# A change to a kernel

A Trainium2 kernel in raw Bass. Each change is traced through the code before it is run; then its result is given, and at the end why.

## The inputs

The reference program's inputs, by name, type and shape:

~~~text
x: float32 [12500, 64]
src: int32 [400000]
dst: int32 [400000]
edge_attr_64: float32 [400000, 64]
edge_type_8: int32 [400000]
node_type_4: int32 [12500]
L0_gnn_W1: float32 [128, 64]
L0_gnn_b1: float32 [64]
L0_gnn_W2: float32 [64, 64]
L0_gnn_b2: float32 [64]
L1_gnn_u: float32 [128, 64]
L1_gnn_W1: float32 [192, 64]
L1_gnn_b1: float32 [64]
L1_gnn_W2: float32 [64, 64]
L1_gnn_b2: float32 [64]
L2_gnn_W_gc: float32 [64, 3]
L2_gnn_b_gc: float32 [1, 3]
L2_gnn_W_lin: float32 [64, 64]
L2_gnn_b_lin: float32 [64]
L3_gnn_Wk: float32 [4, 64, 64]
L3_gnn_Wq: float32 [4, 64, 64]
L3_gnn_Wv: float32 [4, 64, 64]
L3_gnn_Wa: float32 [4, 64, 64]
L3_gnn_rel_att: float32 [4, 8, 16, 16]
L3_gnn_rel_msg: float32 [4, 8, 16, 16]
L3_gnn_rel_pri: float32 [4, 8]
~~~

## The kernel

This version passes the check below. Parts that the changes do not touch are left out, as marked.

~~~python
from contextlib import ExitStack
import concourse.bass as bass
from concourse import mybir
P = 128
SUB = 5
KS = 5
COLS = SUB * KS
F = 64
NB = 7
H, HD, ET, NTY = 4, 16, 8, 4
HR = HD + 1
ROW3 = H * (HR + 1)
# ... lines 13 to 26 left out
AX = mybir.AxisListType.X
def spread(ap, n):
    return ap.unsqueeze(len(ap.shape)).broadcast_to([*ap.shape, n])
def spread_mid(ap, n):
    return ap.unsqueeze(1).broadcast_to([ap.shape[0], n, ap.shape[1]])
def rows(table, index):
    return bass.IndirectOffsetOnAxis(ap=index, axis=0)
class Link:
    def __init__(self, eng, sem, base):
        self.eng, self.sem, self.base, self.n = eng, sem, base, 0
    def __call__(self, ins):
        ins.then_inc(self.sem, 1)
        self.n += 1
        self.eng.wait_ge(self.sem, self.base + self.n)
def gnn_program(nc, x, src, dst, attr, etype, ntype, w, out):
    N, E = x.shape[0], src.shape[0]
    J = E // P
# ... lines 44 to 47 left out
    NT = -(-N // P)
    NP = NT * P
    NBAT = NT // NB
    LAST = N - (NT - 1) * P
    assert E == P * SUB * CL and T * KS == CL and T % 2 == 1 and NT % NB == 0 and NBAT % 2 == 0 and NBAT >= 4
    NPAIR = T * PER
    assert NPAIR >= CL + NT - 1 and E == CL * NC
    def scratch(name, shape, dt=F32):
        return nc.dram_tensor(name, shape, dt, kind="Internal").ap()
    starts_d = scratch("start_rows", (E, F))
# ... lines 58 to 69 stand in the diff
        return d.rearrange("(t p) f -> p t f", p=P)
    with ExitStack() as ctx, ExitStack() as ctx_a, ExitStack() as ctx_e, ExitStack() as ctx_b, ExitStack() as ctx_p, ExitStack() as ctx_0, ExitStack() as ctx_1, ExitStack() as ctx_2:
        def sb(name, shape, dt=F32, stack=ctx):
            return stack.enter_context(nc.sbuf_tensor(name, shape, dt))
        def sem(name):
            return ctx.enter_context(nc.semaphore(name))
        pair = [ctx.enter_context(nc.psum_tensor(f"pair{i}", [P, 1024], F32)) for i in range(2)]
        bank = [ctx.enter_context(nc.psum_tensor(f"bank{i}", [P, 512], F32)) for i in range(4)]
        x_sb = sb("x_sb", [P, NT + NB, F])
        side = sb("side", [P, NT, F])
# ... lines 80 to 93 left out
        eps_c = sb("eps_c", [P, 1])
        far_c = sb("far_c", [P, 1])
        deg = sb("deg", [P, NT])
        dmask = sb("dmask", [P, NT])
        rdeg = sb("rdeg", [P, NT])
        start_x = sb("start_x", [P, NT], I32)
        end_x = sb("end_x", [P, NT], I32)
# ... lines 101 to 126 left out
        pri = sb("pri", [F, H, ET])
        cnt = sb("cnt", [P, NT])
        lo_of = sb("lo_of", [P, NPAIR])
        pair_i = sb("pair_i", [1, 2, NPAIR], I32)
        A = ctx_a
        s_hb = sb("s_hb", [P, SUB, CL + KS], BF16, A)
        d_hi = sb("d_hi", [P, SUB, CL + KS], U8, A)
        d_lo = sb("d_lo", [P, SUB, CL + KS], U8, A)
        zeros = sb("zeros", [P, COLS * F], F32, A)
        at = [sb(f"at{i}", [P, SUB, KS, KEY], F32, A) for i in range(2)]
        st_sh = [sb(f"st_sh{i}", [P, SUB, KS], BF16, A) for i in range(2)]
        st_dh = [sb(f"st_dh{i}", [P, SUB, KS], BF16, A) for i in range(2)]
# ... lines 139 to 144 stand in the diff
        ends_i = sb("ends_i", [P, NT], I32, A)
        jj = sb("jj", [P, NPAIR], I32, A)
        endT = sb("endT", [NT, 1], F32, A)
        words = side[:].rearrange("p t f -> p (t f)")
# ... lines 149 to 161 left out
        joins_i = sb("joins_i", [1, 2, NC], I32, A)
        joins = sb("joins", [1, 2, NC], F32, A)
        rat = sb("rat", [F, ET, F], F32, A)
        xst = sb("xst", [P, NB, F], F32, A)
        bst = [sb(f"bst{i}", [P, NB, F], F32, A) for i in range(2)]
        xTs = [sb(f"xTs{i}", [F, NB, P], F32, A) for i in range(2)]
        oh_s = [sb(f"oh_s{i}", [P, SUB, NT], BF16, A) for i in range(2)]
        oh_lo = [sb(f"oh_lo{i}", [P, SUB, P], BF16, A) for i in range(2)]
        oh_hi = [sb(f"oh_hi{i}", [P, SUB, NT], BF16, A) for i in range(2)]
# ... lines 171 to 188 left out
        hc = sb("hc", [P, SUB, H * HR])
        sm = sb("sm", [P, 8, NB])
        s4 = sb("s4", [P, 6, NB, H])
# ... lines 192 to 194 left out
        run_sb = [sb(f"run_sb{i}", [P, SUB, KS * ROW3], F32, EDG) for i in range(2)]
# ... lines 196 to 202 left out
        wm = [sb(f"wm{i}", [P, SUB, H, HR], F32, EDG) for i in range(2)]
        ta = sb("ta", [P, SUB, H, HR], F32, EDG)
        EDG.close()
        r1 = sb("r1", [P, NT, ROW3])
        ya = [sb(f"ya{i}", [P, NB, F]) for i in range(3)]
        yb = [sb(f"yb{i}", [P, NB, F]) for i in range(3)]
        sq = sb("sq", [P, NB, F])
        cT = sb("cT", [P, NB, P])
        N0 = ctx_0
        tailT = sb("tailT", [P, 2, NC], F32, N0)
        fullT = sb("fullT", [P, 2, NC], F32, N0)
# ... lines 214 to 219 stand in the diff
        N2 = ctx_2
        xm = [sb(f"xm{i}", [P, NB, NTY, F], F32, N2) for i in range(2)]
        xmT = [sb(f"xmT{i}", [P, NTY // 2, P], F32, N2) for i in range(2)]
        kvT = [sb(f"kvT{i}", [P, P], F32, N2) for i in range(2)]
        trow = [sb(f"trow{i}", [P, ET, 2 * F], F32, N2) for i in range(2)]
        N2.close()
        sel = sb("sel", [P, NB, NTY, F])
        src_in = sem("sources_in")
        ids_in, w_in, x_in, oob_in = sem("ids_in"), sem("w_in"), sem("x_in"), sem("joins_in")
        pre, prep_m, wprep2, prep_x = sem("pre"), sem("prep_m"), sem("wprep2"), sem("parts_done")
        cst_c = sem("cst_c")
        cst_p, cst_v, zeroed, prep, wprep = sem("cst_p"), sem("cst_v"), sem("zeroed"), sem("prep"), sem("wprep")
        e0_z = sem("starts_zeroed")
        l_st, l_tr, l_ev, l_mm, l_a, l_b, l_ao = [sem("l_" + n) for n in
                                                 ("staged", "tr", "ev", "mm", "a", "b", "a_out")]
        l_out = [sem(f"l_b_out{i}") for i in range(2)]
        a_st, a_col, a_cnt, a_sum, a_base, a_init, a_oh, a_od, a_pos, a_prod, a_adv, a_red, a_idx, a_hist, a_pre, a_done = [
            sem("a_" + n) for n in ("staged", "key_column", "counted", "totals", "base", "start", "onehot", "onehot_dst",
                                    "ranks", "prod", "advance", "hist_step", "index", "hist", "prefix", "indices")]
        a_tab, a_end, a_ctm = sem("a_pair_tables"), sem("a_ends"), sem("a_count_sums")
# ... lines 240 to 246 stand in the diff
        c_t1, c_s, c_st = sem("c_keep"), sem("c_run"), sem("c_staged")
        d_q, d_pr, d_ar, d_mp, d_m, d_dm, d_ex, d_wm, d_ta, d_acc, d_st = [
            sem("d_" + n) for n in ("side", "prod", "score", "open", "max", "diff", "exp", "wmsg",
                                    "decay", "acc", "staged")]
        g_in = [sem(f"gat_in{i}") for i in range(KS)]
        e_in = [sem(f"side_in{i}") for i in range(2)]
        r_out = [sem(f"run_out{i}") for i in range(2)]
# ... lines 254 to 259 stand in the diff
        n_out = {c: sem(f"n{c}_out") for c in "12"}
        tp1, tp2, tp4, tq = sem("t_xT"), sem("t_proj"), sem("t_prod"), sem("t_queries")
        ta1, ta2, ta3, tv = sem("t_xT_sb"), sem("t_kvT_sb"), sem("t_rows"), sem("t_masked")
        t_o = [sem(f"t_out{i}") for i in range(2)]
        ch_pre, ch_k = sem("ch_pre"), sem("ch_k")
        ch_n = {c: sem(f"ch_n{c}") for c in "123"}
# ... lines 266 to 272 stand in the diff
        def sides(n, t, tp):
            return 16 * n * tiles_of(tp) + t * 8 + (16 if tp == 0 else 8)
        def gathered(eng, n, t, k):
            eng.wait_ge(g_in[k], (n * T + t) * (16 * SUB) + 16 * SUB)
# ... lines 277 to 285 left out
        def update_done(b):
            return 5 * b + (7 if b < NBAT - 1 else 5)
        def columns_made(b):
            return 3 * b if b else 1
# ... lines 290 to 329 left out
        for h in range(H):
            loads.append((w_rel[F + h * HD:F + (h + 1) * HD, :, h * HD:(h + 1) * HD],
# ... lines 332 to 337 left out
        def _(sp):
            ids = lambda v: v.rearrange("(p s i) -> p s i", p=P, s=SUB)
            sp.dma_start(src_i[:, :, 0:CL], ids(src)).then_inc(src_in, 16)
            sp.dma_start(dst_i[:], ids(dst)).then_inc(ids_in, 16)
            sp.dma_start(t_idx[:, :, 0:CL], ids(etype)).then_inc(ids_in, 16)
            sp.wait_ge(zeroed, ZR)
# ... lines 344 to 349 stand in the diff
                sp.dma_start(nt_i[:, 0:NT - 1], ntype[0:N - LAST].rearrange("(t p) -> p t", p=P)).then_inc(x_in, 16)
                sp.dma_start(nt_i[0:LAST, NT - 1:NT], ntype[N - LAST:N].rearrange("(p a) -> p a", a=1)).then_inc(x_in, 16)
            with nc.allow_non_contiguous_dma("weights"):
                for d, s in loads[len(late):]:
                    sp.dma_start(d, s).then_inc(w_in, 16)
            def load_attr(t, tp, first):
                if not first:
                    scattered(sp, t, tp)
                for s in range(SUB):
                    sp.dma_start(at[tp][:, s, :, 0:F], chains(attr)[:, s, bass.ds(t * (KS * F), KS * F)].rearrange(
# ... lines 360 to 369 left out
            with loop(sp, 0, NBAT - 1, 2) as b0:
                for i in range(2):
# ... lines 372 to 374 left out
                    sp.dma_start(node_tiles(tab_b)[:, bass.ds(b * NB, NB), :], bst[i][:]).then_inc(l_out[i], 16)
            sp.wait_ge(l_a, NBAT + 1)
            sp.dma_start(node_tiles(tab_a), side[:]).then_inc(l_ao, 16)
# ... lines 378 to 381 left out
            def first_out(n):
                sp.wait_ge(fr, 16 * SUB * (n + 1))
                sp.dma_start(chains(starts_d)[:, :, 0:F], first_rows[:]).then_inc(fr_w, 16)
# ... lines 385 to 388 left out
            def load_block(j, i):
                at_block = sp.value_load(pair_i[0:1, 0, bass.ds(j, 1)], min_val=0, max_val=CL - 1)
                sp.dma_start(blk[i][:].unsqueeze(1), blocks_d[:, bass.ds(at_block, 1)]).then_inc(p_ld[i], 16)
            def edge_io(c, side_done, run_done, run_d, width, with_side):
                def load(t, tp):
# ... lines 394 to 400 stand in the diff
                        for i in range(PER):
                            sp.wait_ge(p_mm, t * PER + (i - PER + 1))
                            load_block(t * PER + i, i)
                    if with_side:
# ... lines 405 to 418 left out
                if c == "b":
                    for i in range(PER):
                        sp.wait_ge(p_mm, (T - 1) * PER + (i - PER + 1))
# ... lines 422 to 435 left out
            def table_out(c, b, table):
                sp.wait_ge(n_use[c], b + 1)
# ... lines 438 to 457 left out
            for b in range(NBAT):
                sp.wait_ge(n_use["3"], b + 1)
# ... lines 460 to 465 left out
        def _(pool):
# ... lines 467 to 504 left out
                                            ).then_inc(fr, 16)
            def to_starts(t):
                pool.indirect_dma_start(starts_d, rows(starts_d, start_x[:, t:t + 1]), side[:, t, :], None,
# ... lines 508 to 513 stand in the diff
                to_starts(t)
            for i in range(2):
                pool.wait_ge(l_out[i], 16 + 8 * NBAT)
            def tensor_steps(t, k):
                opened = [i for step in SPREAD[:(k + 2) % KS + 1] for i in step]
                pool.wait_ge(b_msg, t * KS + (k - 3))
                pool.wait_ge(p_mm, t * PER + len(opened) - (PER if k < 3 else 0))
            def gathers(c, table, width, staged, per, used):
                def body(t, tp, first):
                    pool.wait_ge(staged, (t + 1) * per)
                    pool.nop(nofuse=True)
                    for k in range(KS):
# ... lines 526 to 532 left out
                        for s in range(SUB):
                            pool.indirect_dma_start(gat[:, k, s, 0:width], None, table,
                                                    rows(table, gi[tp][:, s, k:k + 1])).then_inc(g_in[k], 16)
                each_iteration(pool, body)
            def node_rows(run_d, width, n):
# ... lines 538 to 543 left out
                for s in range(SUB):
                    pool.indirect_dma_start(run_d, rows(run_d, joined_x[:, s:s + 1]), heads[:, s, 0:width], None,
                                            bounds_check=E - 1, oob_is_err=False).then_inc(k_fix, 16)
# ... lines 547 to 568 left out
        def _(act):
            act.wait_ge(zeroed, ZR)
            def stage_x(b):
                act.activation(xst[:], x_sb[:, bass.ds(b * NB, NB), :], ACT.Copy).then_inc(l_st, 1)
            def products(b, i):
                act.wait_ge(l_tr, b + 1)
                stage_x(b + 1)
                act.activation(xTs[i][:, 0:4, :], pair[0][0:F, 0:512].rearrange("p (c n) -> p c n", c=4),
                               ACT.Copy).then_inc(l_ev, 1)
                act.activation(xTs[i][:, 4:NB, :], pair[0][0:F, 512:512 + (NB - 4) * P]
                               .rearrange("p (c n) -> p c n", n=P), ACT.Copy).then_inc(l_ev, 1)
                act.wait_ge(l_mm, b + 1)
                act.wait_ge(l_out[i], b * 8 + (16 if i == 0 else 8))
                act.activation(bst[i][:], pair[1][:, 0:NB * P].rearrange("p (c n) -> p c n", n=P)[:, :, F:2 * F],
                               ACT.Copy).then_inc(l_b, 1)
            def stage_a(t, tp):
                cs = bass.ds(t * KS, KS)
                act.activation(st_sh[tp][:], s_hb[:, :, cs], ACT.Copy).then_inc(a_st, 1)
                act.activation(st_dh[tp][:], d_hi[:, :, cs], ACT.Copy).then_inc(a_st, 1)
                act.activation(st_dl[tp][:], d_lo[:, :, cs], ACT.Copy).then_inc(a_st, 1)
            def key_column(t, tp):
                act.activation(at[tp][:, :, :, AGW], src_i[:, :, bass.ds(t * KS, KS)], ACT.Copy).then_inc(a_col, 1)
# ... lines 591 to 606 left out
            def stage(c, st, index, t, tp, with_pen):
                cs = bass.ds(t * KS, KS)
                act.activation(gi[tp][:], index[:, :, cs], ACT.Copy).then_inc(st, 1)
                if not with_pen:
                    act.activation(ct[tp][:], cont[:, :, cs], ACT.Copy).then_inc(st, 1)
                else:
                    act.activation(pn[tp][:], cont[:, :, cs], ACT.Copy, bias=-FAR, scale=FAR).then_inc(st, 1)
            act.wait_ge(a_done, 1)
            stage("b", b_st, src_i, 0, 0, True)
            def phase_b(t, tp, first):
                for k in range(KS):
# ... lines 618 to 622 left out
                    act.activation(hT[q][:, 0:2, :], bank[q][:, 0:256].rearrange("p (c n) -> p c n", c=2),
                                   ACT.Relu).then_inc(b_h, 1)
                    act.activation(hT[q][0:F, 2, :], bank[q][0:F, 256:384], ACT.Relu).then_inc(b_h, 1)
# ... lines 626 to 630 left out
            def root(c, n, lane):
                act.wait_ge(n_s[c], n + 1)
                act.activation(sm[:, lane + 2, :], sm[:, lane + 1, :], ACT.Sqrt, bias=eps_c[:, 0:1], scale=1.0 / F
                               ).then_inc(n_rt[c], 1)
            def node_columns(c, m):
                for i, n, source in ((0, 4, 0), (4, NB - 4, 512)):
                    act.activation(cT[0:m, i:i + n, :], pair[0][0:m, source:source + n * P].rearrange(
                        "p (c n) -> p c n", c=n), ACT.Copy).then_inc(n_ev[c], 1)
            def hidden1(b):
                act.wait_ge(n_m["1"], hidden_made(b))
                for i, n, source in ((0, 4, 0), (4, NB - 4, 512)):
                    act.activation(hTn[0:F, i:i + n, :], pair[1][0:F, source:source + n * P].rearrange(
                        "p (c n) -> p c n", c=n), ACT.Relu, bias=c_1[:, 0:1]).then_inc(n_ev["1"], 1)
            def columns1(b):
                act.wait_ge(n_m["1"], columns_made(b))
# ... lines 646 to 669 stand in the diff
                if not first:
                    act.wait_ge(c_s, t * KS)
                stage("c", c_st, src_i, t + 1, 1 - tp, False)
            each_iteration(act, phase_c)
            def columns2(b):
                act.wait_ge(n_m["2"], b * 2 + 1)
                node_columns("2", F)
            def evac_xm(n):
                act.wait_ge(tp1, n + 1)
                act.activation(xmT[n % 2][:], bank[0][:, n % 2 * 256:n % 2 * 256 + 256].rearrange("p (a n) -> p a n", a=2),
                               ACT.Copy).then_inc(ta1, 1)
            def evac_kv(n):
                act.wait_ge(tp2, n + 1)
                act.activation(kvT[n % 2][:], bank[1][:, n % 2 * P:n % 2 * P + P], ACT.Copy).then_inc(ta2, 1)
            def evac_rows(n):
                for hb in range(2):
# ... lines 686 to 688 left out
                    act.activation(trow[n % 2][:, :, hb * F:(hb + 1) * F],
                                   pair[1][:, 512 * hb:512 * hb + 512].rearrange("p (e f) -> p e f", e=ET),
                                   ACT.Copy).then_inc(ta3, 1)
            columns2(0)
            root("2", 0, 4)
# ... lines 694 to 708 left out
            def phase_d(t, tp, first):
                for k in range(KS):
# ... lines 711 to 716 left out
                    act.activation(wm[q][:, :, :, HD], dm[q][:, 1, :, :], ACT.Exp).then_inc(d_ex, 1)
# ... lines 718 to 723 left out
            act.activation(fullT[0:H * HR, :, :], fullT[0:H * HR, :, :], ACT.Exp).then_inc(k_ev, 1)
            act.wait_ge(k_sc, 2)
            act.activation(hw[:, 1:3], hw[:, 1:3], ACT.Exp).then_inc(k_ev, 1)
            def columns3(b):
                act.wait_ge(n_m["3"], b * 2 + 1)
                for i, n in ((0, 4), (4, NB - 4)):
                    act.activation(cT[0:F, i:i + n, :], bank[i // 4][0:F, 0:n * P].rearrange("p (c n) -> p c n", c=n),
                                   ACT.Copy).then_inc(n_ev["3"], 1)
            columns3(0)
            for b in range(NBAT):
                if b + 1 < NBAT:
                    columns3(b + 1)
                root("3", b, 4)
        @block.tensor
        def _(pe):
            def transposes(dst_pair, source, m):
                pe.nop(nofuse=True)
                for i in range(NB):
# ... lines 742 to 748 stand in the diff
                    last = pe.matmul(bank[0][0:F, e * F:(e + 1) * F], rat[:, e, :], rat[:, e, :], start=True, stop=True)
                last.then_inc(prep_m, 1)
                pe.matmul(bank[1][0:F, 0:1], w1u_1[:], u_col[:], start=True, stop=True).then_inc(prep_m, 1)
                pe.wait_ge(wprep, 3)
# ... lines 753 to 770 left out
            hist = bank[2][:, 0:NT]
            pe.matmul(hist, zero_bf[:], zero_bf[:, 0:NT], start=True, stop=False, skip_group_check=True)
            acc = bank[3][:, 0:SUB * NT]
# ... lines 774 to 809 left out
            pe.matmul(bank[1][:, 0:NT], ones[:], deg[:], start=True, stop=True).then_inc(a_hist, 1)
            pe.wait_ge(a_end, 1)
            pe.transpose(bank[2][0:NT, 0:P], ends[:, 3, :], ident[:]).then_inc(a_hist, 1)
# ... lines 813 to 818 left out
            def rows_T(t, tp, k, early):
# ... lines 820 to 828 left out
                pe.transpose(bank[q][0:F, 2 * P:3 * P], ub[q][:, 4, :], ident[:]).then_inc(b_tr, 1)
# ... lines 830 to 841 left out
            def bucket_sums(j, i, early):
                pe.wait_ge(p_oh, j + 1)
                if not early:
                    pe.wait_ge(p_ac, j - 1)
# ... lines 846 to 848 left out
                last.then_inc(p_mm, 1)
# ... lines 850 to 860 left out
            def carry(n, width, parts):
                pe.wait_ge(k_tl, n + 1)
                for j in range(parts):
                    for s in range(SUB):
                        last = pe.transpose(pair[j][0:width, s * P:(s + 1) * P], tails[:, s, j, 0:width], ident[:])
                last.then_inc(k_tr, 1)
                pe.wait_ge(k_fu, n + 1)
                for j in range(parts):
                    into = carT[0:width, j, 0:NC].rearrange("w (p s) -> w s p", s=SUB)
                    for s in range(SUB):
                        last = pe.transpose(bank[j][:, s * width:(s + 1) * width], into[:, s, :],
                                            ident[0:width, 0:width])
                last.then_inc(k_tb, 1)
# ... lines 874 to 879 stand in the diff
                pe.wait_ge(n_ev["1"], columns_done(b))
                for i, n in ((0, 4), (4, NB - 4)):
                    last = pe.matmul(pair[1][0:F, i * P:(i + n) * P], w1_1[:],
                                     cT[:, i:i + n, :].rearrange("p c n -> p (c n)"), start=True, stop=True)
                last.then_inc(n_m["1"], 1)
                if b + 1 < NBAT:
                    columns1(b + 1)
                pe.wait_ge(n_ev["1"], hidden_done(b))
                for i in range(NB):
                    last = pe.matmul(bank[0][:, i * F:(i + 1) * F], hTn[:, i, :], w2_1[:], start=True, stop=True)
                last.then_inc(n_m["1"], 1)
            carry(1, F, 1)
            def columns2(b):
                pe.wait_ge(n_v["2"], b + 1)
                if b:
                    pe.wait_ge(n_ev["2"], 2 * b)
                transposes(pair[0], ya[b % 3], F).then_inc(n_m["2"], 1)
            def products2(b):
                pe.wait_ge(n_ev["2"], 2 * b + 2)
                if b:
                    pe.wait_ge(n_s["2"], b)
                for i in range(NB):
                    last = pe.matmul(bank[2][:, i * (F + 3):(i + 1) * (F + 3)], cT[0:F, i, :], w_2[:],
                                     start=True, stop=True)
                last.then_inc(n_m["2"], 1)
# ... lines 905 to 952 left out
            for b in range(NBAT):
                pe.wait_ge(n_v["3"], b + 1)
# ... lines 955 to 957 left out
                last.then_inc(n_m["3"], 1)
                pe.wait_ge(n_ev["3"], b * 2 + 2)
# ... lines 960 to 965 left out
                last.then_inc(n_m["3"], 1)
        @block.vector
        def _(v):
            TT = v.tensor_tensor
            TS = v.tensor_scalar
# ... lines 971 to 974 left out
            v.memset(zeros[:], 0.0).then_inc(zeroed, 1)
            v.memset(x_sb[:, NT - 1:NT + NB, :], 0.0).then_inc(zeroed, 1)
            v.memset(w_rel[:], 0.0).then_inc(zeroed, 1)
            v.memset(w2_0[:], 0.0).then_inc(zeroed, 1)
            v.memset(src_i[:, :, CL:CL + KS], 0).then_inc(zeroed, 1)
            v.memset(t_idx[:, :, CL:CL + KS], 0).then_inc(zeroed, 1)
            v.memset(cont[:, :, CL:CL + KS], 0.0).then_inc(zeroed, 1)
            v.memset(cont[:, :, 0:1], 0.0).then_inc(zeroed, 1)
            v.memset(nt_i[:], 0).then_inc(zeroed, 1)
# ... lines 984 to 989 left out
            for i in range(2):
                v.memset(at[i][:, :, :, F:F + 1], 1.0).then_inc(pre, 1)
            v.memset(zero_bf[:], 0.0).then_inc(pre, 1)
# ... lines 993 to 999 stand in the diff
            v.tensor_copy(iota_bf[:], iota_i[:]).then_inc(cst_v, 1)
            link(v.tensor_copy(hcol[:], iota_i[:]))
            link(v.tensor_copy(up_bf[:], upper[:]))
            link(TS(lo_bf[:], upper[:], -1.0, 1.0, ALU.mult, ALU.add))
            v.wait_ge(zeroed, ZR)
            v.wait_ge(src_in, 16)
            def part(parts, ids_, *ops):
                link(TS(part_i[:], ids_[:, :, 0:CL], *ops))
# ... lines 1008 to 1013 left out
            for s in range(SUB):
                for c in range(CL // CHUNK):
# ... lines 1016 to 1018 left out
                    TT(of_hi[n % 2][:], spread_mid(iota_bf[:, 0:HIS], CHUNK), spread(d_hi[:, s, cols_], HIS), ALU.is_equal
                       ).then_inc(a_cnt, 1)
                    TT(of_lo[n % 2][:], spread_mid(iota_bf[:, 0:LOS], CHUNK), spread(d_lo[:, s, cols_], LOS), ALU.is_equal
# ... lines 1022 to 1037 left out
            v.tensor_tensor_scan(ends[:, 1, :], ones[:, 0:NT], ends[:, 0, :], 0.0, ALU.mult, ALU.add).then_inc(ch_pre, 1)
# ... lines 1039 to 1060 left out
            def weights():
# ... lines 1062 to 1068 left out
                for ty in range(NTY):
                    TS(nmask[:, ty, 0:NT], nt_i[:], float(ty), None, ALU.is_equal).then_inc(wprep2, 1)
# ... lines 1071 to 1077 left out
                TT(w_rel[0:F, :, 0:F].rearrange("p e (h d) -> p e h d", h=H),
                   bank[0][0:F, :].rearrange("p (e h d) -> p e h d", e=ET, h=H),
                   spread(pri[:].rearrange("p h e -> p e h"), HD), ALU.mult).then_inc(wprep, 1)
                TT(c_1[:], bank[1][0:F, 0:1], b1_1[:], ALU.add).then_inc(wprep2, 1)
                link(v.tensor_copy(fj[:], pair[0][:, 0:NC]))
                TS(fjp[:], fj[:], 1.0, FAR, ALU.subtract, ALU.mult).then_inc(wprep, 1)
# ... lines 1084 to 1104 left out
            def positions(t, tp, k, first):
# ... lines 1106 to 1110 left out
                TT(prod[q][:], bank[3][:, 0:SUB * NT].rearrange("p (s h) -> p s h", s=SUB), oh_s[q][:], ALU.mult
                   ).then_inc(a_prod, 1)
                v.wait_ge(a_prod, n + 1)
                with nc.allow_low_precision(reason="one whole number of each row is not zero"):
                    v.tensor_reduce(ag_idx[tp][:, k, :], prod[q][:], AX, ALU.add).then_inc(a_idx, 1)
# ... lines 1116 to 1126 left out
            v.tensor_copy(deg[:], bank[2][:, 0:NT]).then_inc(a_pre, 1)
            v.wait_ge(a_hist, 2)
            W = lambda i: nwork[:, i, :]
            link(v.tensor_copy(W(0), bank[1][:, 0:NT]))
            v.tensor_tensor_scan(W(1), ones[:, 0:NT], W(0), 0.0, ALU.mult, ALU.add).then_inc(ch_pre, 1)
            link.n += 1
            v.wait_ge(ch_pre, link.n)
# ... lines 1134 to 1144 stand in the diff
            U = lambda i: ends[:, i, :]
            link(TS(U(2), U(1), -(NC - 1) / 2.0, 1.0 / NC, ALU.add, ALU.mult))
            link(v.tensor_copy(ends_i[:], U(2)))
            link(v.tensor_copy(U(2), ends_i[:]))
            link(TS(U(2), U(2), float(CL - 1), None, ALU.min))
            TT(U(3), U(2), hcol[:, 0:NT], ALU.add).then_inc(a_end, 1)
            v.wait_ge(a_hist, 3)
            link(v.tensor_copy(endT[:], bank[2][0:NT, 0:1]))
            TS(past[:], jj[0:NT, :], endT[:, 0:1], None, ALU.is_gt).then_inc(a_end, 1)
            v.wait_ge(a_hist, 4)
            link(TS(lo_of[:], pair[0][:, 0:NPAIR], float(P), None, ALU.mult))
            link(TT(past[0:1, :], jj[0:1, :], pair[0][0:1, 0:NPAIR], ALU.subtract))
            link(TS(pair_i[0:1, 0, :], past[0:1, :], float(CL - 1), None, ALU.min))
            TS(pair_i[0:1, 1, :], pair[0][0:1, 0:NPAIR], float(NT - 1), None, ALU.min).then_inc(a_tab, 1)
# ... lines 1159 to 1164 left out
            link(v.memset(cnt[:], 0.0))
# ... lines 1166 to 1169 left out
            def cols(a, b):
                return a[:, b * NB:(b + 1) * NB]
            def x_rows(b):
                return x_sb[:, b * NB:(b + 1) * NB, :]
# ... lines 1174 to 1183 left out
            def open_max(t, tp, k, first):
                TT(p1[:], previous(tp, k, F, first), spread(pn[tp][:, :, k], F), ALU.add).then_inc(b_p1, 1)
# ... lines 1186 to 1195 left out
            v.memset(side[:], 0.0).then_inc(p_zero, 1)
            v.wait_ge(p_zero, 1)
            def open_bucket(t, i, first):
                j = t * PER + i
                v.wait_ge(p_ld[i], t * 16 + 16)
                if not (first and i < 2):
                    v.wait_ge(p_mm, j - 1)
                v.scalar_tensor_tensor(ohb[i % 2][:], spread_mid(iota_bf[:], SUB), lo_of[:, bass.ds(j, 1)],
                                       spread(blk[i][:, :, AGW], P), ALU.add, ALU.is_equal).then_inc(p_oh, 1)
            def add_bucket(j, i, first):
                tile = v.value_load(pair_i[0:1, 1, bass.ds(j, 1)], min_val=0, max_val=NT - 1)
                v.wait_ge(p_mm, j + 1)
                if not first:
                    v.wait_ge(p_ac, j)
                TT(side[:, bass.ds(tile, 1), :], side[:, bass.ds(tile, 1), :], pair[i % 2][:, 0:F].unsqueeze(1), ALU.add)
                TT(cnt[:, bass.ds(tile, 1)], cnt[:, bass.ds(tile, 1)], pair[i % 2][:, F:AGW], ALU.add).then_inc(p_ac, 1)
# ... lines 1212 to 1241 left out
            v.wait_ge(p_ac, T * PER)
# ... lines 1243 to 1247 left out
            def carry(n, width, parts, run_done):
                v.wait_ge(run_done, NG)
                if parts == 1:
                    v.tensor_copy(tails[:, :, 0, 0:width], run_view(0, width)[:, :, KS - 1, :]).then_inc(k_tl, 1)
                else:
# ... lines 1253 to 1255 left out
                    v.tensor_copy(o[:, :, 1], spread(r[:, :, :, HR], HR)).then_inc(k_tl, 1)
# ... lines 1257 to 1267 left out
                elif n == 1:
                    v.tensor_tensor_scan(upto(0), J0, tT(0), 0.0, ALU.mult, ALU.add).then_inc(k_fu, 1)
                else:
# ... lines 1271 to 1277 left out
                    v.tensor_tensor_scan(upto(0), fT(0), tT(0), 0.0, ALU.mult, ALU.add).then_inc(k_fu, 1)
                v.wait_ge(k_tb, n + 1)
                v.wait_ge(k_in, 16 * SUB * (n + 1))
                if parts == 1:
                    TT(heads[:, :, 0:width], heads[:, :, 0:width],
                       bank[0][:, 0:SUB * width].rearrange("p (s f) -> p s f", s=SUB), ALU.max if n == 0 else ALU.add
                       ).then_inc(k_row, 1)
                else:
                    o = heads[:].rearrange("p s (h d) -> p s h d", h=H)
                    i0, i1 = [bank[j][:, 0:SUB * width].rearrange("p (s h d) -> p s h d", s=SUB, h=H) for j in (0, 1)]
                    kept = hc[:].rearrange("p s (h d) -> p s h d", h=H)
# ... lines 1289 to 1292 left out
                    klink(TT(o[:, :, :, 0:HR], o[:, :, :, 0:HR], spread(hw[:, 1], HR), ALU.mult))
                    klink(TT(kept, i0, spread(hw[:, 2], HR), ALU.mult))
                    TT(o[:, :, :, 0:HR], o[:, :, :, 0:HR], kept, ALU.add).then_inc(k_row, 1)
            def norm(c, link, y, lane, roots, dst):
                mean, var, std, scale = [sm[:, lane + i, :] for i in range(4)]
                link(v.tensor_reduce(mean, y, AX, ALU.add))
                link(TS(mean, mean, -1.0 / F, None, ALU.mult))
                link(TT(y, y, spread(mean, F), ALU.add))
                link(TT(sq[:], y, y, ALU.mult))
                v.tensor_reduce(var, sq[:], AX, ALU.add).then_inc(n_s[c], 1)
                v.wait_ge(n_rt[c], roots)
                link(v.reciprocal(scale, std))
                return TT(dst, y, spread(scale, F), ALU.mult)
# ... lines 1306 to 1344 stand in the diff
                v.wait_ge(c_st, t * 2 + 2)
                v.wait_ge(r_out[tp], sides(1, t, tp))
                for k in range(KS):
                    n = t * KS + k
                    if not (first and k == 0):
                        v.wait_ge(c_s, n)
                    TT(p1[:], previous(tp, k, F, first), spread(ct[tp][:, :, k], F), ALU.mult).then_inc(c_t1, 1)
# ... lines 1352 to 1355 left out
            def gather2(b):
                r = rows_in(b, 1)
                if b >= 3:
                    v.wait_ge(n_m["2"], (b - 3) * 2 + 1)
                TT(ya[b % 3][:], r[:, :, 0:F], spread(cols(dr, b), F), ALU.mult).then_inc(n_v["2"], 1)
            def update2(b):
                z = yb[b % 3][:]
                o = bank[2][:, 0:NB * (F + 3)].rearrange("p (c f) -> p c f", c=NB)
                g = sq[:, :, 0:3]
                v.wait_ge(n_m["2"], b * 2 + 2)
                link2(TT(g, o[:, :, F:F + 3], spread_mid(bgc[:], NB), ALU.add))
                link2(TS(g, g, 0.0, None, ALU.max))
                link2(v.tensor_reduce(sm[:, 0, :], g, AX, ALU.max))
                link2(TT(g, g, spread(sm[:, 0, :], 3), ALU.is_equal))
# ... lines 1370 to 1374 left out
            def typed(b):
                if b >= 2:
                    v.wait_ge(tp1, NB * (b - 1))
                TT(xm[b % 2][:], x_rows(b).unsqueeze(2).broadcast_to([P, NB, NTY, F]),
                   nmask[:, :, b * NB:(b + 1) * NB].rearrange("p y t -> p t y").unsqueeze(3).broadcast_to([P, NB, NTY, F]),
                   ALU.mult).then_inc(tv, 1)
# ... lines 1381 to 1403 left out
            def weigh(t, tp, k):
                n, q = t * KS + k, (tp + k) % 2
                v.wait_ge(d_ex, n * 2 + 2)
                TT(wm[q][:, :, :, 0:HD], gat[:, k, :, F:2 * F].rearrange("p s (h d) -> p s h d", h=H),
                   spread(wm[q][:, :, :, HD], HD), ALU.mult).then_inc(d_wm, 1)
            def decay(t, tp, k, first):
# ... lines 1410 to 1412 left out
                TT(ta[:], before3(tp, k, first)[:, :, :, 0:HR], spread(al[q][:], HR), ALU.mult).then_inc(d_ta, 1)
# ... lines 1414 to 1418 left out
            def phase_d(t, tp, first):
# ... lines 1420 to 1422 left out
                for k in range(KS):
# ... lines 1424 to 1432 left out
                    TT(pr[:], gat[:, k, :, 0:F], cur[:], ALU.mult).then_inc(d_pr, 1)
# ... lines 1434 to 1439 left out
                    v.tensor_reduce(ar[:], pr[:].rearrange("p s (h d) -> p s h d", h=H), AX, ALU.add
# ... lines 1441 to 1443 left out
                    TT(mp[:], before3(tp, k, first)[:, :, :, HR], spread(pn[tp][:, :, k], H), ALU.add
# ... lines 1445 to 1458 left out
            def gather3(b):
                a = rows_in(b, 2).rearrange("p c (h d) -> p c h d", h=H)
                inv = s4[:, b % 3]
                if b >= 3:
# ... lines 1463 to 1469 stand in the diff
                z = yb[b % 3][:]
                v.wait_ge(n_m["3"], b * 2 + 2)
                for c0, n, o in ((0, 4, pair[1]), (4, NB - 4, pair[0])):
                    ins = TT(sel[:, c0:c0 + n], o[:, 0:n * 256].rearrange("p (c a f) -> p c a f", c=n, a=NTY),
                             nmask[:, :, b * NB + c0:b * NB + c0 + n].rearrange("p y t -> p t y").unsqueeze(3)
                             .broadcast_to([P, n, NTY, F]), ALU.mult)
                    if c0 == 0:
                        link3(ins)
                    else:
                        ins.then_inc(tv, 1)
                v.wait_ge(tv, NBAT + b + 1)
                link3(TT(sel[:, :, 0:2], sel[:, :, 0:2], sel[:, :, 2:4], ALU.add))
                link3(TT(z, sel[:, :, 0], x_rows(b), ALU.add))
                link3(TT(z, z, sel[:, :, 1], ALU.add))
# ... lines 1484 to 1490 stand in the diff
            "L3_gnn_Wv", "L3_gnn_Wa", "L3_gnn_rel_msg", "L3_gnn_rel_pri"]
def kernel(**inputs):
    import numpy as _np
    import concourse.bacc as _bacc
# ... lines 1495 to 1509 left out
~~~

## The check

Each version is built for the chip and then run in the instruction-level simulator with its race detector on. The run must end, and the outputs must be finite and agree with the reference within bounds. A version can fail by a data race, a semaphore race, a deadlock, NaN or inf, wrong values, a read of memory that it has not written, or a refusal by the build. The simulator fills memory that was never written with NaN and refuses most reads of bytes that still belong to an earlier tile.

## Change 1, to the kernel above

~~~diff
--- before.py
+++ after.py
@@ -58,12 +58,12 @@
     perm_d = scratch("perm", (E, KEY))
     tab_a = scratch("tab_a", (NP, F))
     tab_b = scratch("tab_b", (NP, F))
-    run0 = scratch("run0", (E, F))
+    run0 = scratch("run0", (E + 1, F))
     tab_x2 = scratch("tab_x2", (NP, F))
-    run2 = scratch("run2", (E, F))
+    run2 = scratch("run2", (E + 1, F))
     tab_q = scratch("tab_q", (NP, F))
     tab_t = scratch("tab_t", (NP * ET, 2 * F))
-    run3 = scratch("run3", (E, ROW3))
+    run3 = scratch("run3", (E + 1, ROW3))
     def chains(d):
         return d.rearrange("(p s i) f -> p s (i f)", p=P, s=SUB)
     def node_tiles(d):
@@ -139,6 +139,7 @@
         st_dl = [sb(f"st_dl{i}", [P, SUB, KS], BF16, A) for i in range(2)]
         ag_idx = [sb(f"ag_idx{i}", [P, KS, SUB], I32, A) for i in range(2)]
         hcol = sb("hcol", [P, P], F32, A)
+        none = sb("none", [1, 2, ROW3], F32, A)
         cntp = sb("cntp", [P, SUB, NT], F32, A)
         base = sb("base", [P, SUB, NT], F32, A)
         ends = sb("ends", [P, 4, NT], F32, A)
@@ -214,6 +215,8 @@
         carT = sb("carT", [P, 2, NC + 1], F32, N0)
         N0.close()
         N1 = ctx_1
+        yz = [sb(f"yz{i}", [P, 2, NB, F], F32, N1) for i in range(2)]
+        sq2 = sb("sq2", [P, 2, NB, F], F32, N1)
         comb = [sb(f"comb{i}", [P, NB, 2 * F], F32, N1) for i in range(3)]
         hTn = sb("hTn", [F + 1, NB, P], F32, N1)
         N1.close()
@@ -240,7 +243,7 @@
         a_ld = [sem(f"a_ld{i}") for i in range(2)]
         a_sc = [sem(f"a_scat{i}") for i in range(2)]
         p_ld = [sem(f"p_block{i}") for i in range(PER)]
-        p_oh, p_mm, p_ac, p_zero = [sem("p_" + n) for n in ("onehot", "sums", "added", "zeroed")]
+        p_oh, p_mm, p_ac, p_zero, p_mean, p_copy = [sem("p_" + n) for n in ("onehot", "sums", "added", "zeroed", "means", "mean_cols")]
         fr, fr_w, scat = sem("first_rows_in"), sem("first_rows_out"), sem("starts_scattered")
         b_p1, b_a, b_s, b_u, b_tr, b_h, b_msg, b_st = [
             sem("b_" + n) for n in ("open", "side", "run", "sum", "tr", "relu", "msg", "staged")]
@@ -254,6 +257,7 @@
         k_tl, k_tr, k_ev, k_fu, k_tb, k_row, k_in, k_fix, k_sc = [
             sem("k_" + n) for n in ("tails", "tr", "ev", "full", "trback", "rows", "heads_in", "heads_out", "scan")]
         prv = sem("before_in")
+        none_out = sem("edgeless_rows_out")
         n_r = [sem(f"n_rows{b}") for b in range(NBAT)]
         n_use, n_v, n_s, n_rt, n_m, n_ev = [{c: sem(f"n{c}_{n}") for c in "123"} for n in
                                             ("used", "dve", "squares", "root", "pe", "act")]
@@ -266,7 +270,7 @@
         o_out = sem("out_written")
         def run_view(tp, width):
             return run_sb[tp][:, :, 0:KS * width].rearrange("p s (k f) -> p s k f", f=width)
-        ZR = 10
+        ZR = 11
         SPREAD = [[0], [1], [2, 3], [4], [5]]
         def tiles_of(tp):
             return (T + 1 - tp) // 2
@@ -344,6 +348,8 @@
             with nc.allow_non_contiguous_dma("one index of each row of chains"):
                 sp.dma_start(before_i[1:P, 0:1], dst.rearrange("(p i) -> p i", p=P)[0:P - 1, SUB * CL - 1:SUB * CL]
                              ).then_inc(prv, 16)
+            for run_d, which, width in ((run0, 0, F), (run2, 0, F), (run3, 1, ROW3)):
+                sp.dma_start(run_d[E:E + 1, :], none[:, which, 0:width]).then_inc(none_out, 16)
             sp.dma_start(x_sb[:, 0:NT - 1, :], node_tiles(x[0:N - LAST, :])).then_inc(x_in, 16)
             sp.dma_start(x_sb[0:LAST, NT - 1, :], x[N - LAST:N, :]).then_inc(x_in, 16)
             with nc.allow_non_contiguous_dma("small index rows"):
@@ -394,7 +400,7 @@
                     sp.dma_start(edge0[tp][:].rearrange("p s k f -> p s (k f)"),
                                  chains(starts_d)[:, :, bass.ds(t * (KS * F), KS * F)]).then_inc(e_in[tp], 16)
                 def store(t, tp):
-                    sp.dma_start(chains(run_d)[:, :, bass.ds(t * (KS * width), KS * width)],
+                    sp.dma_start(chains(run_d[0:E, :])[:, :, bass.ds(t * (KS * width), KS * width)],
                                  run_view(tp, width).rearrange("p s k f -> p s (k f)")).then_inc(r_out[tp], 16)
                 def body(t, tp):
                     if c == "b":
@@ -508,6 +514,7 @@
                                         bounds_check=E - 1, oob_is_err=False).then_inc(scat, 16)
             pool.wait_ge(l_ao, 16)
             pool.wait_ge(a_done, 1)
+            pool.wait_ge(none_out, 48)
             pool.wait_ge(e0_z, 16 * T)
             first_of_chains(tab_a, l_ao, 16)
             for t in range(NT):
@@ -646,24 +653,42 @@
                 node_columns("1", P)
             def update1(b):
                 act.wait_ge(n_m["1"], update_made(b))
+                if b >= 2:
+                    act.wait_ge(n_use["1"], b - 1)
+                act.activation(yz[b % 2][:, 1], bank[0][:, 0:NB * F].rearrange("p (c f) -> p c f", c=NB), ACT.Relu
+                               ).then_inc(n_ev["1"], 1)
+            def roots1(i, low, high):
+                act.wait_ge(n_s["1"], i + 1)
+                act.activation(sm[:, 4 + low:4 + high, :], sm[:, 2 + low:2 + high, :], ACT.Sqrt, bias=eps_c[:, 0:1],
+                               scale=1.0 / F).then_inc(n_rt["1"], 1)
+            def mean_columns(b):
                 if b >= 3:
-                    act.wait_ge(n_use["1"], b - 2)
-                act.activation(yb[b % 3][:], bank[0][:, 0:NB * F].rearrange("p (c f) -> p c f", c=NB), ACT.Relu
-                               ).then_inc(n_ev["1"], 1)
-            root("1", 0, 0)
+                    act.wait_ge(n_m["1"], columns_made(b - 3))
+                act.activation(comb[b % 3][:, :, F:2 * F], side[:, b * NB:(b + 1) * NB, :], ACT.Copy).then_inc(p_copy, 1)
+            act.wait_ge(p_mean, 1)
+            for b in range(3):
+                mean_columns(b)
+            roots1(0, 0, 1)
             columns1(0)
             hidden1(0)
-            root("1", 1, 0)
+            roots1(1, 0, 1)
             columns1(1)
-            for b in range(NBAT):
-                if b + 2 < NBAT:
-                    root("1", 2 + 2 * b, 0)
+            for b in range(NBAT - 3):
                 update1(b)
-                root("1", 3 + 2 * b if b + 2 < NBAT else NBAT + b, 4)
-                if b + 1 < NBAT:
-                    hidden1(b + 1)
-                if b + 2 < NBAT:
-                    columns1(b + 2)
+                roots1(b + 2, 0, 2)
+                hidden1(b + 1)
+                columns1(b + 2)
+                mean_columns(b + 3)
+            roots1(NBAT - 1, 0, 1)
+            update1(NBAT - 3)
+            hidden1(NBAT - 2)
+            columns1(NBAT - 1)
+            roots1(NBAT, 1, 2)
+            update1(NBAT - 2)
+            hidden1(NBAT - 1)
+            roots1(NBAT + 1, 1, 2)
+            update1(NBAT - 1)
+            roots1(NBAT + 2, 1, 2)
             act.wait_ge(n_use["1"], NBAT)
             stage("c", c_st, src_i, 0, 0, False)
             def phase_c(t, tp, first):
@@ -742,7 +767,7 @@
                     last = pe.transpose(dst_pair[0:m, i * P:(i + 1) * P], source[:, i, 0:m], ident[:])
                 return last
             pe.wait_ge(cst_v, 3)
-            pe.wait_ge(pre, 5)
+            pe.wait_ge(pre, 6)
             def weights():
                 pe.wait_ge(wprep, 2)
                 for e in range(ET):
@@ -874,6 +899,7 @@
             carry(0, F, 1)
             def columns1(b):
                 pe.wait_ge(n_v["1"], b + 1)
+                pe.wait_ge(p_copy, b + 1)
                 transposes(pair[0], comb[b % 3], 2 * F).then_inc(n_m["1"], 1)
             columns1(0)
             for b in range(NBAT):
@@ -993,7 +1019,9 @@
             v.memset(eps_c[:], LN_EPS).then_inc(pre, 1)
             v.memset(nmask[:, :, NT:NT + 1], 0.0).then_inc(pre, 1)
             v.memset(before_i[:, 0:1], -1).then_inc(zeroed, 1)
-            v.wait_ge(pre, 5)
+            v.memset(none[:], 0.0).then_inc(pre, 1)
+            v.wait_ge(pre, 6)
+            v.memset(none[:, 1].rearrange("a (h d) -> a h d", h=H)[:, :, HD], 1.0).then_inc(zeroed, 1)
             link = Link(v, ch_pre, 0)
             v.wait_ge(cst_p, 7)
             v.tensor_copy(idn_bf[:], ident[:]).then_inc(cst_v, 1)
@@ -1134,11 +1162,12 @@
             link(TT(W(1), W(1), W(0), ALU.subtract))
             link(TT(W(1), W(1), bank[0][:, 0:NT], ALU.add))
             link(TT(W(2), W(1), deg[:], ALU.add))
-            link(TS(W(2), W(2), -1.0, 0.0, ALU.add, ALU.max))
-            link(v.tensor_copy(end_x[:, 0:NT], W(2)))
             link(TS(W(3), deg[:], 0.0, SKIP, ALU.is_equal, ALU.mult))
             link(TT(start_x[:], W(1), W(3), ALU.add))
             link(TS(dmask[:], deg[:], 1.0, None, ALU.min))
+            link(TS(W(2), W(2), -1.0 - E, None, ALU.add))
+            link(TT(W(2), W(2), dmask[:], ALU.mult))
+            link(TS(end_x[:, 0:NT], W(2), float(E), None, ALU.add))
             link(TS(W(4), deg[:], 1.0, None, ALU.max))
             link(v.reciprocal(rdeg[:], W(4)))
             link(TT(dr[:], rdeg[:], dmask[:], ALU.mult))
@@ -1306,39 +1335,66 @@
             def rows_in(b, n):
                 v.wait_ge(n_r[b], 16 * NB * (n + 1))
                 return r1[:, b * NB:(b + 1) * NB, :]
-            def stages(first, second):
-                first(0)
-                first(1)
-                for b in range(NBAT):
-                    if b + 2 < NBAT:
-                        first(b + 2)
-                    second(b)
             link1, link2, link3 = [Link(v, ch_n[c], 0) for c in "123"]
             roots = {c: 0 for c in "123"}
             def root_of(c):
                 roots[c] += 1
                 return roots[c]
-            def gather1(b):
-                y, both = ya[b % 3][:], comb[b % 3]
+            def open1(b, slot):
                 r = rows_in(b, 0)
-                link1(TT(y, r[:, :, 0:F], spread(cols(dmask, b), F), ALU.mult))
-                link1(TT(y, y, x_rows(b), ALU.add))
+                return TT(yz[slot][:, 0], r[:, :, 0:F], x_rows(b), ALU.add)
+            def close1(b):
+                z = yz[b % 2][:, 1]
+                v.wait_ge(n_ev["1"], update_done(b))
+                return TT(z, z, comb[b % 3][:, :, 0:F], ALU.add)
+            def norms1(i, slot, low, high):
+                y = yz[slot][:, low:high]
+                s2 = sq2[:, low:high]
+                mean, var, std, scale = [sm[:, 2 * n + low:2 * n + high, :] for n in range(4)]
+                link1(v.tensor_reduce(mean, y, AX, ALU.add))
+                link1(TS(mean, mean, -1.0 / F, None, ALU.mult))
+                link1(TT(y, y, spread(mean, F), ALU.add))
+                link1(TT(s2, y, y, ALU.mult))
+                v.tensor_reduce(var, s2, AX, ALU.add).then_inc(n_s["1"], 1)
+                v.wait_ge(n_rt["1"], i + 1)
+                link1(v.reciprocal(scale, std))
+            def input1(b, slot):
                 if b >= 3:
                     v.wait_ge(n_m["1"], columns_made(b - 3))
-                link1(norm("1", link1, y, 0, root_of("1"), both[:, :, 0:F]))
-                TT(both[:, :, F:2 * F], side[:, b * NB:(b + 1) * NB, :], spread(cols(cnt, b), F), ALU.mult
-                   ).then_inc(n_v["1"], 1)
-            def update1(b):
-                y = yb[b % 3][:]
-                v.wait_ge(n_ev["1"], update_done(b))
-                link1(TT(y, y, comb[b % 3][:, :, 0:F], ALU.add))
-                norm("1", link1, y, 4, root_of("1"), x_rows(b)).then_inc(n_use["1"], 1)
+                TT(comb[b % 3][:, :, 0:F], yz[slot][:, 0], spread(sm[:, 6, :], F), ALU.mult).then_inc(n_v["1"], 1)
+            def output1(b):
+                TT(x_rows(b), yz[b % 2][:, 1], spread(sm[:, 7, :], F), ALU.mult).then_inc(n_use["1"], 1)
+            def first1(b, i, slot):
+                link1(open1(b, slot))
+                norms1(i, slot, 0, 1)
+                input1(b, slot)
+                v.wait_ge(n_v["1"], b + 1)
+            def both1(b):
+                link1(open1(b + 2, b % 2))
+                link1(close1(b))
+                norms1(b + 2, b % 2, 0, 2)
+                input1(b + 2, b % 2)
+                output1(b)
+                v.wait_ge(n_v["1"], b + 3)
+                v.wait_ge(n_use["1"], b + 1)
+            def second1(b, i):
+                link1(close1(b))
+                norms1(i, b % 2, 1, 2)
+                output1(b)
                 v.wait_ge(n_use["1"], b + 1)
             klink(TS(cnt[:], cnt[:], 1.0, None, ALU.max))
             klink(v.reciprocal(cnt[:], cnt[:]))
             carry(0, F, 1, b_s)
-            link1(v.memset(hTn[F:F + 1, :, :], 1.0))
-            stages(gather1, update1)
+            link1(TT(side[:], side[:], spread(cnt[:], F), ALU.mult))
+            v.memset(hTn[F:F + 1, :, :], 1.0).then_inc(p_mean, 1)
+            v.wait_ge(p_mean, 1)
+            first1(0, 0, 0)
+            first1(1, 1, 1)
+            for b in range(NBAT - 3):
+                both1(b)
+            first1(NBAT - 1, NBAT - 1, (NBAT - 3) % 2)
+            for b in range(NBAT - 3, NBAT):
+                second1(b, b + 3)
             v.wait_ge(n_out["1"], 16 * NBAT)
             link1(TT(x_sb[:, 0:NT, :], x_sb[:, 0:NT, :], spread_mid(blin[:], NT), ALU.add))
             def phase_c(t, tp, first):
@@ -1463,7 +1519,6 @@
                     v.wait_ge(n_v["3"], b - 2)
                     v.wait_ge(n_m["3"], (b - 3) * 2 + 1)
                 link3(v.reciprocal(inv, a[:, :, :, HD]))
-                link3(TT(inv, inv, spread(cols(dmask, b), H), ALU.mult))
                 TT(ya[b % 3][:].rearrange("p c (h d) -> p c h d", h=H), a[:, :, :, 0:HD], spread(inv, HD), ALU.mult
                    ).then_inc(n_v["3"], 1)
             def update3(b):
@@ -1484,7 +1539,11 @@
                 norm("3", link3, z, 4, root_of("3"), x_rows(b)).then_inc(n_use["3"], 1)
                 v.wait_ge(n_use["3"], b + 1)
             carry(2, H * HR, 2, d_acc)
-            stages(gather3, update3)
+            gather3(0)
+            for b in range(NBAT):
+                if b + 1 < NBAT:
+                    gather3(b + 1)
+                update3(b)
 _INS = ["x", "src", "dst", "edge_attr_64", "edge_type_8", "node_type_4"]
 _WEIGHTS = ["L0_gnn_W1", "L0_gnn_b1", "L0_gnn_W2", "L0_gnn_b2", "L1_gnn_u", "L1_gnn_W1", "L1_gnn_b1",
             "L1_gnn_W2", "L1_gnn_b2", "L2_gnn_W_gc", "L2_gnn_b_gc", "L2_gnn_b_lin", "L3_gnn_Wk", "L3_gnn_Wq",
~~~

### Trace

1. The hunks, in order.
 - `run0`, `run2` and `run3` in DRAM gain a row E.
 - `none` [1,2,72] joins stack A.
 - `yz` (two slots) and `sq2` join stack N1, ahead of `comb` and `hTn`.
 - New semaphores are `p_mean`, `p_copy` and `none_out`. `ZR` goes from 10 to 11.
 - SP sends three DMAs from `none` to row E. `store` slices `run_d[0:E, :]`. Pool waits `none_out` 48.
 - Act's layer-1 sequence is rewritten with `roots1`, `mean_columns`, and a ReLU into `yz`.
 - PE waits `pre` 6 and `p_copy`.
 - Vector adds two memsets of `none`, a new `end_x`, the layer-1 pair pipeline, `side` scaled in place, no `dmask` in `gather3`, and an explicit layer-3 loop in place of `stages`.

2. Start counts. `zeroed` increments are zeros, x_sb, w_rel, w2_0, src_i, t_idx, cont, cont, nt_i (9), `before_i` (10), and the second memset of `none` (11 = ZR). `pre` counts two for `at`, then zero_bf, eps_c, nmask and none: 6. The second memset of `none` follows `v.wait_ge(pre, 6)`, so the overwrite is ordered. SP passes `sp.wait_ge(zeroed, ZR)` before its DMAs read `none`. Both halves are written by then.

3. Contents of row E. `ROW3` = 4*18 = 72. In `none[:, 1]`, viewed as 4 by 18, column HD = 16 gets 1.0. `gather3` divides by `a[:, :, :, HD]` and multiplies `a[:, :, :, 0:HD]`: 1/1 times 0 gives 0, which is what `dmask` gave. Layer 1 reads zeros plus x, as before. Layer 2 keeps `dr`, which contains `dmask`.

4. `end_x`. For deg > 0: (W2 - 1 - E)*1 + E = W2 - 1. For deg = 0: 0 + E = E. All are whole numbers in fp32. `dmask` is linked before its use. Does the gather accept index E? The body of `node_rows` is left out. Its old index was clamped only below, at 0, so nothing printed gives it a bound. The printed scatter into run_d keeps `bounds_check=E - 1`, so row E is never overwritten by it. The `store` slice keeps the `chains` factorisation E = P*SUB*CL.

5. Row E visibility. Three DMAs give 48 on `none_out`, and the full count means all landed (the Trainium skill, DMA page). Pool waits it before `first_of_chains`, so before any node gather.
 Could stack A's bytes be reused while SP still reads `none`? Anything issued by Pool, or fed by its first gathers, is behind the wait. Act's `stage("b", ...)` waits only `a_done`, and the placement of `gi` and `pn` is left out. This stays a small open risk.

6. Space. `yz` 2*3584 = 7168, `sq2` 3584, `comb` 3*3584 = 10752, `hTn` 3584: N1 = 25088 bytes. N2 is xm 14336 + xmT 2048 + kvT 1024 + trow 8192 = 25600. Both stacks start at the same base, so the peak does not grow there. `none` costs 576 bytes.

7. N1 aliases. N0 holds tailT, fullT and carT (15368 bytes with NC = 640), all finished once Vector has passed `v.wait_ge(k_tb, n + 1)`. Act's `comb` write comes behind `p_mean`, which Vector raises after the carry.
 `comb` and `hTn` now reach beyond N0 into bytes that EDG may have held, and these writes precede `rows_in`. Could a run_sb store still be reading? Vector passed `k_in` 16*SUB, the gather of joined run rows, which depends on finished stores; the issuing waits are left out. `hc` is printed before EDG's tensors; the line for `heads` is not printed.

8. `sm` lanes. mean 0-1, var 2-3, std 4-5, scale 6-7. `roots1` reads `2 + low:2 + high` and writes `4 + low:4 + high`. `input1` uses 6 and `output1` uses 7. Shapes are [P,k,7] against [P,k,7,64], and the reduction over X fits. Reuse is closed by the `n_rt` wait before, and by the `n_v` and `n_use` waits after each step.

9. Root counts. Vector: i=0, i=1, `both1(b)` i=b+2 up to NBAT-2, `first1(NBAT - 1, NBAT - 1, ...)`, then NBAT, NBAT+1, NBAT+2. Act issues the same sequence: 0, 1, b+2 with lanes 0:2, NBAT-1 with lane 0:1, then three with 1:2. For NBAT = 4 that is 0,1,2,3,4,5,6 on both sides, with equal lanes.

10. `n_ev["1"]`. Act keeps columns(0), hidden(0), columns(1), then update(b), hidden(b+1), columns(b+2). After update(b) the count is 2(b+2)+2(b+1)+(b+1) = 5b+7. For b=0 that is 7, and for NBAT=4, b=2 it is 17. The last is 20 = 5*3+5. `update_done` agrees.

11. `yz` slots. update1(b) fills `yz[b % 2][:, 1]` after `n_use` b-1, which is output1(b-2). open1(b+2) fills half 0 after the previous input1 on that slot, closed by the `n_v` wait. For NBAT=4, first1(3) uses slot 1, last used by first1(1). The concurrent update1(1) writes half 1, a disjoint range.

12. `comb`. In both1(b), input1(b+2) overwrites the slot of b-1, whose close1 ran one trip earlier; PE's read is covered by `columns_made(b - 3)` (3 for 1, 6 for 2, matching the PE order). first1(NBAT-1) overwrites the slot of NBAT-4, closed in the last both1. `mean_columns(b)` touches only F:2F, whose sole reader is PE, under the same wait. PE waits both `n_v` and `p_copy` before transposing.

13. Cycle test, middle trip b. Vector both1(b) needs update1(b). That needs PE's update product, which comes after columns1(b+1) with `n_v` b+2 (raised by both1(b-1)) and `p_copy` b+2. Mean column b+1 was issued by Act in trip b-2, or up front. Act then waits for the root from both1(b), then hidden1(b+1), then columns1(b+2), which needs `n_v` b+3; both1(b) raises it after that root. At the tail, columns1(NBAT-1) needs first1(NBAT-1), which precedes second1(NBAT-3). No cycle.

14. `p_mean`. The `side` product is linked, then the hTn memset increments and Vector waits it. Act reads `side` after that. PE reads row F of hTn after `n_v`, which is later. `cnt` was inverted under klink first, and memset at partition 64 is unchanged.

15. Layer 3. gather3(b+1) precedes update3(b). Act's root(b) follows columns3(b+1), which needs PE's transposes of b+1, fed by that gather. No hold from update3(b) is printed before those transposes. The `b >= 3` waits on `n_v` b-2 and `n_m` (b-3)*2+1 are already met. `stages` has no printed caller left; the layer-2 driver is among the omitted lines, while Act's `columns2(0)`, `root("2", 0, 4)` opening does not contradict its own loop.

16. Weighing. No printed line yields a fault. The riskiest new access is Act's early write of `comb` in `mean_columns`, closed by `p_mean` after the carry and by `columns_made(b - 3)` later. Residual doubts are the placement of `gi` and `pn` over `none`, and the unseen gather bound. The forecast is a pass.

Verdict before the run: it passes the check (chance of passing: 77 in 100).

### Result

The version passed the check. It also gave the right result on a Trainium2 chip.

## Why change 1 passed

A near version read memory that it had not written, or went out of bounds:

~~~text
RuntimeError: Attempt to read data for sbuf tensor yz0 (id: 165) accessed memory that's potentially conflicting with
  - sel (line 73, 
~~~

From that version to this one:

~~~diff
--- before.py
+++ after.py
@@ -217,4 +217,5 @@
         N1 = ctx_1
         yz = [sb(f"yz{i}", [P, 2, NB, F], F32, N1) for i in range(2)]
+        sq2 = sb("sq2", [P, 2, NB, F], F32, N1)
         comb = [sb(f"comb{i}", [P, NB, 2 * F], F32, N1) for i in range(3)]
         hTn = sb("hTn", [F + 1, NB, P], F32, N1)
@@ -1349,6 +1350,5 @@
             def norms1(i, slot, low, high):
                 y = yz[slot][:, low:high]
-                s2 = sel[:].rearrange("p c a f -> p (c a f)")[:, 0:2 * NB * F].rearrange(
-                    "p (a c f) -> p a c f", a=2, c=NB)[:, low:high]
+                s2 = sq2[:, low:high]
                 mean, var, std, scale = [sm[:, 2 * n + low:2 * n + high, :] for n in range(4)]
                 link1(v.tensor_reduce(mean, y, AX, ALU.add))
~~~

The easiest place to break was where the squares of `norms1` go. `yz` sits first in stack N1. N1 is closed, N2 is opened and closed, and `sel` is then allocated in the freed space.

`sel` holds 7*4*64*4 = 7168 bytes per partition, and `yz0` and `yz1` hold 3584 each. From the printed order, `sel` therefore most likely lies exactly over the two.

The near version wrote its squares to the first 2*NB*F = 896 floats of `sel`, which is 3584 bytes, the span of `yz0`. `TT(s2, y, y, ALU.mult)` then put squares over the centred rows that `input1` and `output1` still had to read. The message names this pair: a read of `yz0` in conflict with `sel`. Which read was refused first is not shown; likely it is the one in `input1` during `first1(0, 0, 0)`.

`sq2 = sb("sq2", [P, 2, NB, F], F32, N1)` prevents this. It is allocated while N1 is open, so it is disjoint from `yz`, `comb` and `hTn`, and `s2 = sq2[:, low:high]` uses it.

`sel` still overlies `yz`, but its printed writes are in `update3`, later on Vector than `output1` and its `n_use` wait. The rule on stale bytes is the checker's; the overlay comes from the code.

The trace in hindsight. The forecast was right. Steps 8 to 13 carry the layer-1 pipeline, and their counts recompute, among them 5b+7, 17 and 20 for `n_ev["1"]` and roots 0 to 6 for NBAT = 4. Step 6 adds N1 to 25088 bytes and N2 to 25600, both correct, but uses the sums only for space. It and step 7 leave out that `sel` lies over `yz`, the hazard of the near version; step 16 names `comb` instead.

Steps 4, 5, 7 and 15 rest partly on left-out lines. The pass settles for the simulator the gather of row E, the reuse of the bytes of `none` and of EDG, and the removal of `stages`; the chip gave the right result too.

To carry over. When a change puts scratch data in a tensor declared after a stack was closed, add up the byte offsets and compare them with the closed stack's tensors that are still to be read. Scratch that must live beside them belongs in the same open stack, or in a tensor declared before that stack's own tensors and still held, as `sm` and `cT` are here.
